# A change to a kernel

A Trainium2 kernel in raw Bass. Each change is traced through the code before it is run; then its result is given, and at the end why.

## The inputs

The reference program's inputs, by name, type and shape:

~~~text
x: float32 [3125, 256]
src: int32 [50000]
dst: int32 [50000]
edge_weight1: float32 [50000, 1]
L0_gnn_mW1: float32 [513, 256]
L0_gnn_mb1: float32 [256]
L0_gnn_ln_g: float32 [256]
L0_gnn_ln_b: float32 [256]
L0_gnn_mW2: float32 [256, 256]
L0_gnn_mb2: float32 [256]
L0_gnn_uW1: float32 [512, 256]
L0_gnn_ub1: float32 [256]
L0_gnn_uW2: float32 [256, 256]
L0_gnn_ub2: float32 [256]
L0_mix_Wqkv: float32 [1536, 256]
L0_mix_Wout: float32 [256, 512]
L0_mix_bout: float32 [256]
L0_ffn_gamma: float32 [256]
L0_ffn_beta: float32 [256]
L0_ffn_Wr: float32 [256, 8]
L0_ffn_br: float32 [8]
L0_ffn_W1: float32 [8, 256, 512]
L0_ffn_b1: float32 [8, 512]
L0_ffn_W2: float32 [8, 512, 256]
L0_ffn_b2: float32 [8, 256]
~~~

## The kernel

This version passes the check below. Parts that the changes do not touch are left out, as marked.

~~~python
import concourse.bass as bass
from concourse import mybir
from contextlib import ExitStack
F32 = mybir.dt.float32
F32R = mybir.dt.float32r
F16 = mybir.dt.float16
I32 = mybir.dt.int32
U32 = mybir.dt.uint32
U16 = mybir.dt.uint16
ALU = mybir.AluOpType
ACT = mybir.ActivationFunctionType
AX = mybir.AxisListType
EPS = 1e-5
ROUND = 12582912.0
RSQRT_MAGIC = 1597463007
class Steps:
    def __init__(self, engine, semaphore):
        self.engine, self.semaphore, self.count, self.turns = engine, semaphore, 0, None
    def did(self, instruction):
        instruction.then_inc(self.semaphore, 1)
        self.count += 1
    def join(self):
        self.engine.wait_ge(self.semaphore, self.count if self.turns is None else self.turns + self.count)
# ... lines 24 to 28 left out
def gps_layer(nc, x, src, dst, edge_weight1, mW1, mb1, ln_g, ln_b, mW2, mb2, uW1, ub1, uW2, ub2,
# ... lines 30 to 32 left out
    NP = 125
    NB = N // NP
    EC = E // NP
    KD = D // 128
    G = 2
# ... lines 38 to 46 left out
    UNITS = ((E + NB * GROUPS * (CHUNK - 1)) // CHUNK + NB * (UNIT_CHUNKS - 1)) // UNIT_CHUNKS
# ... lines 48 to 55 left out
    NE, _, HID = W1.shape
    HC = HID // 128
    TOPK = 2
    SLOT_TILES = (TOPK * N + NE * 127) // 128
    KT = TOPK * NB
# ... lines 61 to 68 left out
    with ctx:
        def sem(name):
            return ctx.enter_context(nc.semaphore(name))
# ... lines 72 to 76 left out
        def at(name, shape, dt, owner, byte=0):
            return nc.alloc_sbuf_tensor_at(name, shape, dt, offset=place[owner] + byte)
# ... lines 79 to 83 left out
        def inside(name, shape, dt, owner):
            t = at(name, shape, dt, owner, filled[owner])
            filled[owner] += nbytes(shape, dt)
            assert filled[owner] <= size_of[owner], (owner, name, filled[owner])
            return t
        NODE = NB * D * 4
# ... lines 90 to 100 left out
        res = at("res_t", [128, NB, D], F32, "res")
# ... lines 102 to 139 left out
        assert 2 * NODE >= 2 * GC * 4 * (128 + 4 * PLACES) + GC * 4 * PLACES
# ... lines 141 to 143 left out
        lane_e, place_e, dst_e, row_e = (at(n, [128, EC], F32, "work", 1600 * i)
                                         for i, n in enumerate(("lane_e_t", "place_e_t", "dst_e_t", "row_e_t")))
        w_hi_e, w_lo_e = (at(n, [128, EC], F32R, "work", 1600 * (4 + i)) for i, n in enumerate(("w_hi_e_t", "w_lo_e_t")))
        sort_sb = at("sort_sb_t", [128, GROUPS, RUNS, CHUNK, 4], F32, "edges")
        table_in = at("table_in_t", [128, LOADS, 512], F32, "work", 20480)
        bias_bc = at("bias_bc_t", [128, D], F32, "work", 32768)
        bout_bc = at("bout_bc_t", [128, D], F32, "work", 33792)
        wkv_nat = at("wkv_nat_t", [128, 2 * QC, D], F32, "work", 20480)
        wout_nat = at("wout_nat_t", [128, KD, NQ], F32, "work", 28672)
        dst_stage = [at(f"dst_stage{i}", [128, D], F32, "work", 1024 * i) for i in range(2)]
        kv_sq = at("kv_sq_t", [128, 2 * NQ], F32, "work", 2048)
        k_n = [at(f"k_n{i}", [128, NQ], F32, "work", 6144 + 2048 * i) for i in range(2)]
        v_n = [at(f"v_n{i}", [128, NQ], F32, "work", 10240 + 2048 * i) for i in range(2)]
        msg1 = at("msg1_t", [128, TURN, G, D], F32, "work")
        hotT = at("hotT_t", [128, 2, UE], F32R, "work", 20480)
        msg1n = at("msg1n_t", [128, 2, G, D], F32, "work", 22528)
        SPLIT = (KD * G - 1) * 128
        msg1T_hi = at("msg1T_hi_t", [128, 2, SPLIT], F32R, "work", 26624)
        msg1T_f = at("msg1T_f_t", [128, 2, 128], F32, "work", 29696)
        msg1T_lo = at("msg1T_lo_t", [128, 2, SPLIT], F32R, "weights")
        msg2 = at("msg2_t", [128, 2, G, D], F32, "work", 30720)
        aggT = [at(f"aggT{i}", [128, KD, 4, NP], F32, "work", 4096 * i) for i in range(2)]
        hidT = [at(f"hidT{i}", [128, KD, 4, NP], F32, "work", 8192 + 4096 * i) for i in range(2)]
        xm = at("xm_t", [128, NB, D], F32, "work")
        x2T = [at(f"x2T{i}", [128, KD, NP], F32, "work", NODE + 1024 * i) for i in range(2)]
        assert 8192 + 4096 * 2 <= NODE
        w1_sb = at("w1_sb_t", [128, NE, KD, HID], F32, "src_hi")
        b1_bc = at("b1_bc_t", [128, NE, HID], F32, "src_hi", 32768)
        w2_sb = at("w2_sb_t", [128, NE, HC, D], F32, "blocks")
        w2_rest = at("w2_rest_t", [128, NE, HC, D], F32R, "blocks")
        w2_lead = at("w2_lead_t", [128, NE, HC, D], F32R, "weights")
        b2_bc = at("b2_bc_t", [128, NE, D], F32, "blocks", 32768)
        slot_x = [at(f"slot_x{i}", [128, D], F32, "work", 1024 * i) for i in range(4)]
        slot_xT = [at(f"slot_xT{i}", [128, KD, 128], F32, "work", 4096 + 1024 * i) for i in range(2)]
        slot_h = [at(f"slot_h{i}", [128, HID], F32, "work", 6144 + 2048 * i) for i in range(2)]
        slot_hT = [at(f"slot_hT{i}", [128, HC, 128], F32R, "work", 10240 + 2048 * i) for i in range(2)]
        slot_hR = [at(f"slot_hR{i}", [128, HC, 128], F32R, "work", 24576 + 2048 * i) for i in range(2)]
        slot_y = [at(f"slot_y{i}", [128, D], F32, "work", 14336 + 1024 * i) for i in range(2)]
        slot_z = [at(f"slot_z{i}", [128, D], F32, "work", 16384 + 1024 * i) for i in range(2)]
        sum_a = at("sum_a_t", [128, N * D // 128], F32, "res")
        sum_b = at("sum_b_t", [128, N * D // 128], F32, "work")
        BATCH = 5
        tile_hot = at("tile_hot", [128, 2, BATCH, SLOT_TILES], F32, "work", NODE + 4480)
        tile_val = at("tile_val", [128, 2, BATCH, 2, SLOT_TILES], F32, "work", NODE)
        w = lambda n, s, t=F32: inside(n, s, t, "weights")
# ... lines 189 to 191 left out
        hot = at("hot_t", [128, TURN, G, 128], F32R, "weights", filled["weights"])
        wkvT = w("wkvT", [128, KD, 2 * NQ])
        wq_nat = w("wq_nat", [128, QC, D])
        ident_r = at("ident_r", [128, 128], F32R, "weights", filled["weights"] - 2048)
        w2_hi = at("w2_hi_t", [128, KD, D], F32R, "weights", filled["weights"])
# ... lines 197 to 207 left out
        earlier = s("earlier", [128, 128])
        ones = s("ones", [128, 128])
# ... lines 210 to 219 left out
        logit0 = s("logit0", [128, NE])
        eps2_col = s("eps2_col", [128, 1])
# ... lines 222 to 224 left out
        meanvar = s("meanvar", [128, NB, 2])
        rstd = s("rstd", [128, NB])
# ... lines 227 to 230 left out
        wmean = at("wmean", [128, KD * 2 * HEADS], F32, "work", 15360)
        lb_bc = at("lb_bc_t", [128, KD, 128], F32, "work", 17408)
        shift = at("shift_t", [128, D], F32, "work", 18432)
        beta_bc = at("beta_bc_t", [128, KD, 128], F32, "work", 14336)
# ... lines 235 to 240 left out
        nw_t = s("nw_t", [128, 2, G])
        place["w2c_raw"], size_of["w2c_raw"], filled["w2c_raw"] = place["weights"] + 4096, 2048, 0
        e = lambda n, sh, t=F32: inside(n, sh, t, "w2c_raw")
        est = e("est", [128, TURN, G, 6])
        emv = e("emv", [128, TURN, G, 2])
        nw_y = e("nw_y", [128, TURN, G])
        nw_b = e("nw_b", [128, TURN, G])
        nw_v = e("nw_v", [128, 2, G])
        nw_s = e("nw_s", [128, 2, G])
# ... lines 250 to 257 stand in the diff
        top_e = at("top_e", [128, NB, 8], U32, "edges", 6400)
        top_f = inside("top_f", [128, TOPK, NB], F32, "late")
        slot_i = inside("slot_i", [128, TOPK, NB], I32, "late")
# ... lines 261 to 267 stand in the diff
        e_til = inside("e_til", [128, NE], F32, "late")
        e_end = inside("e_end", [128, NE], F32, "late")
        e_le = at("e_le", [1, SLOT_TILES, NE], F32, "edges", 0)
        tile_f = inside("tile_f", [1, SLOT_TILES], F32, "late")
        tile_e = inside("tile_e", [1, SLOT_TILES], I32, "late")
        lane_hot = inside("lane_hot", [128, 2, BATCH, 128], F32, "late")
        slot_q = inside("slot_q", [128, 2, KT], I32, "late")
        lane_f = inside("lane_f", [128, KT], F32, "late")
        slot_t = inside("slot_t", [128, KT], F32, "late")
        from_row = inside("from_row", [128, SLOT_TILES], I32, "late")
        to_row = inside("to_row", [128, SLOT_TILES], I32, "late")
        no_token = inside("no_token", [128, SLOT_TILES], F32, "late")
        gate = inside("gate", [128, SLOT_TILES + 2], F32, "late")
        gate_now = inside("gate_now", [128, 4], F32, "late")
        ps = ctx.enter_context(nc.psum_tensor("ps", [128, 8, 512], F32))
        def bank(b, n=512, rows=128, first=0):
            return ps[0:rows, b, first:first + n]
        edges_in, x_in, mw1_in, bw_in = sem("edges_in"), sem("x_in"), sem("mw1_in"), sem("bw_in")
        wmix_in, small_in, upd_w_in, uw1_in = sem("wmix_in"), sem("small_in"), sem("upd_w_in"), sem("uw1_in")
        zeros_out, recs_in = sem("zeros_out"), sem("recs_in")
        consts, fills, sort_consts = sem("consts"), sem("fills"), sem("sort_consts")
        dve_step, act_step, pool_step = sem("dve_step"), sem("act_step"), sem("pool_step")
        wT_ps, wT_sb = sem("wT_ps"), sem("wT_sb")
        src_in, onehot_ok, place_ps, placed, prep_ps, prep_ok = (sem(n) for n in (
# ... lines 292 to 294 left out
        reached_ok, sort_in, sort_ps, sort_ok, chunk_ps, chunk_ok = (sem(n) for n in (
            "reached_ok", "sort_in", "sort_ps", "sort_ok", "chunk_ps", "chunk_ok"))
        scattered, table_ps = sem("scattered"), sem("table_ps")
        table_sb = sem("table_sb")
        var_ok, sd_ok, xn_ok, xnT_ps, xnT_sb = sem("var_ok"), sem("sd_ok"), sem("xn_ok"), sem("xnT_ps"), sem("xnT_sb")
        pads_ok, tab_ps, tab_sb, dst_sb = sem("pads_ok"), sem("tab_ps"), sem("tab_sb"), sem("dst_sb")
        dst_out = [sem(f"dst_out{i}") for i in range(2)]
        kv_ps, sq_sb, v_sb, ss_ok, kvsd_ok, kn_ok, dots_ps = (sem(n) for n in (
            "kv_ps", "sq_sb", "v_sb", "ss_ok", "kvsd_ok", "kn_ok", "dots_ps"))
        wrg_ok, router_ps, logit0_ok, hpre_ps, mixed_ps, mixed_ok, hpre_sb = (sem(n) for n in (
            "wrg_ok", "router_ps", "logit0_ok", "hpre_ps", "mixed_ps", "mixed_ok", "hpre_sb"))
        wkv_centered, diag_ok, mixP_ps, mixP_sb, mixG_ps, mixG_sb = (sem(n) for n in (
            "wkv_centered", "diag_ok", "mixP_ps", "mixP_sb", "mixG_ps", "mixG_sb"))
        row_in = [sem(f"row_in{k}") for k in range(TURN)]
        hot_ready, hotT_ps, hotT_sb, pre_ps, pre_sb, msg1_sb, msg1n_sb = (sem(n) for n in (
            "hot_ready", "hotT_ps", "hotT_sb", "pre_ps", "pre_sb", "msg1_sb", "msg1n_sb"))
        hot_weight, rstd_ok, newton_step = sem("hot_weight"), sem("rstd_ok"), sem("newton_step")
        msg1T_ps, msg1T_sb, msg1T_lo_sb, w2_split, msg2_ps, msg2_sb, sum_ps, sum_sb = (sem(n) for n in (
            "msg1T_ps", "msg1T_sb", "msg1T_lo_sb", "w2_split", "msg2_ps", "msg2_sb", "sum_ps", "sum_sb"))
        aggT_ps, aggT_sb, hid_ps, hid_pre, hid_sb, upd_ps, x2_ok = (sem(n) for n in (
            "aggT_ps", "aggT_sb", "hid_ps", "hid_pre", "hid_sb", "upd_ps", "x2_ok"))
        var2_ok, sd2_ok, rstd2_ok, xm_ok, x2T_ps, x2T_sb, logit_ps = (sem(n) for n in (
# ... lines 317 to 322 stand in the diff
        slot_in = [sem(f"slot_in{k}") for k in range(4)]
        added = [sem(f"added{i}") for i in range(2)]
        total_zero, gate_ok, sz_sb = sem("total_zero"), sem("gate_ok"), sem("sz_sb")
        sum_in, sum_ok = [sem(f"sum_in{g}") for g in range(5)], sem("sum_ok")
        sxT_ps, sxT_sb, sh_ps, sh_pre, sh_sb, shT_ps, shT_lead, shT_sb, sy_ps, sy_sb = (sem(n) for n in (
            "sxT_ps", "sxT_sb", "sh_ps", "sh_pre", "sh_sb", "shT_ps", "shT_lead", "shT_sb", "sy_ps", "sy_sb"))
        w2_lead_ok, w2_rest_ok = sem("w2_lead_ok"), sem("w2_rest_ok")
        stored = sem("stored")
# ... lines 331 to 333 left out
        CH = [list(range(t, min(t + 4, NB))) for t in range(0, NB, 4)]
        LAST = UNITS + 9
        PEEL = (UNITS // TURN - 1) * TURN
        def here(m, count):
            return not isinstance(m, int) or 0 <= m < count
# ... lines 339 to 346 left out
        def after(engine, semaphore, count):
            if not isinstance(count, int) or count > 0:
                engine.wait_ge(semaphore, count)
# ... lines 350 to 374 left out
        def flat(t):
# ... lines 376 to 379 left out
        def _(sp):
# ... lines 381 to 386 left out
            sp.dma_start(res[0:NP], x.rearrange("(p t) d -> p t d", p=NP)).then_inc(x_in, 16)
# ... lines 388 to 430 left out
            sp.dma_start(totals[0][0:N].rearrange("(p t) d -> p t d", p=NP), res[0:NP]).then_inc(total_in, 16)
            for i in range(2):
                sp.wait_ge(added[i], 8 * SLOT_TILES)
            for g in range(5):
                F = slice(PART * g, PART * (g + 1))
                sp.dma_start(sum_a[:, F], flat(totals[0])[:, F]).then_inc(sum_in[g], 16)
            for g in range(5):
                F = slice(PART * g, PART * (g + 1))
                sp.wait_ge(sum_ok, g + 1)
                sp.dma_start(flat(out)[:, F], sum_a[:, F]).then_inc(stored, 16)
            sp.wait_ge(stored, 80)
        @block.gpsimd
        def _(pool):
# ... lines 444 to 459 left out
            pool.memset(eps2_col[:], EPS * EPS).then_inc(consts, 1)
# ... lines 461 to 509 left out
            def edge_group(i, turn=TURN):
                for k in range(turn):
                    half = k // HALF
                    if k % HALF == 0:
                        some = min(HALF, turn - k)
                        for q in range(k, k + some):
                            after(pool, row_in[q], 32 * i)
                        st.did(pool.tensor_copy(stage_idx[:, half, 0:G * some],
                                                recs[:, bass.ds(G * (TURN * i + k), G * some), 0]))
                        st.join()
                    after(pool, msg1n_sb, TURN * (i - 1) + k + 1)
# ... lines 521 to 531 left out
                st.enter(i, 2, 2 + TURN)
                edge_group(i)
            st.leave(UNITS // TURN - 2)
            if UNITS % TURN:
# ... lines 536 to 545 stand in the diff
                               xm[0:NP, 5 * g:5 * g + 5, :]).then_inc(xm_out, 16)
            def fetch(n):
                if n < SLOT_TILES:
                    after(pool, sxT_ps, n - 3)
                    pool.indirect_dma_start(
                        out=slot_x[n % 4][:], out_offset=None, in_=xm_table,
                        in_offset=bass.IndirectOffsetOnAxis(from_row[:, n:n + 1], 0)).then_inc(slot_in[n % 4], 16)
            AHEAD = 8
# ... lines 554 to 558 left out
            for n in range(SLOT_TILES):
                pool.wait_ge(sz_sb, n + 1)
                after(pool, added[n % 2], 16 * (n // 2))
# ... lines 562 to 566 left out
        def _(pe):
            def turn(out_, in_, rows):
                return pe.transpose(out_, in_, ident[0:rows, 0:rows])
# ... lines 570 to 728 left out
            pe.wait_ge(hpre_sb, len(CH))
            blk = {}
            def edge_step(n, k):
# ... lines 732 to 782 left out
                if here(m_, UNITS):
# ... lines 784 to 788 left out
                    m.then_inc(sum_ps, 1)
# ... lines 790 to 793 left out
            def turn_sums(c):
                if c >= 1:
                    pe.wait_ge(aggT_sb, c)
                for k in range(KD):
                    for i, t in enumerate(CH[c]):
                        m = turn(bank(k, NP, first=i * NP), agg[0:NP, t, k * 128:k * 128 + 128], NP)
                m.then_inc(aggT_ps, 1)
            def hidden(c):
# ... lines 802 to 804 left out
                for f in range(KD):
                    for k in range(KD):
                        m = pe.matmul(bank(2 + f, len(CH[c]) * NP), uw1_sb[:, KD + k, f * 128:f * 128 + 128],
                                      aggT[c % 2][:, k, 0:len(CH[c]), :], start=(k == 0), stop=(k == KD - 1))
                m.then_inc(hid_ps, 1)
            def turn_x2(t):
                pe.wait_ge(x2_ok, t + 1)
                if t >= 1:
                    pe.wait_ge(x2T_sb, t)
                for k in range(KD):
                    m = turn(bank(6, NP, first=k * NP), res[0:NP, t, k * 128:k * 128 + 128], NP)
# ... lines 816 to 821 stand in the diff
                m.then_inc(logit_ps, 1)
            turn_sums(0)
            hidden(0)
            for c, blocks in enumerate(CH):
                if c + 1 < len(CH):
# ... lines 827 to 829 left out
                for i, t in enumerate(blocks):
                    if t >= 2:
                        pe.wait_ge(x2_ok, t - 1)
                    for f in range(KD):
                        m = pe.matmul(bank(4 + t % 2, D, rows=NP), hidT[c % 2][:, f, i, :], uw2_sb[:, f, :],
# ... lines 835 to 837 left out
                        turn_x2(t - 1)
                    if t >= 2:
                        route(t - 2)
            turn_x2(NB - 1)
# ... lines 842 to 850 stand in the diff
                    m = pe.matmul(bank(5, 2 * SLOT_TILES), lane_hot[0:NP, g % 2, c, :],
                                  tile_val[0:NP, g % 2, c].rearrange("p v s -> p (v s)"),
# ... lines 853 to 859 stand in the diff
                load_experts(mybir.EngineType.PE, ex, n, k)
                m_ = n
                if here(m_, SLOT_TILES):
                    pe.wait_ge(sxT_sb, m_ + 1)
                    after(pe, sh_pre, m_ - 1)
# ... lines 865 to 870 left out
                if here(m_, SLOT_TILES):
                    pe.wait_ge(slot_in[(k + 1) % 4], 16 * ((m_ - (k + 1) % 4) // 4) + 16 if isinstance(m_, int)
                               else (m_ - (k + 1) % 4) * 4 + 16)
                    after(pe, sxT_sb, m_)
# ... lines 875 to 878 left out
                if here(m_, SLOT_TILES):
                    pe.wait_ge(sh_sb, m_ + 1)
                    after(pe, shT_sb, m_ - 1)
                    for c in range(HC):
                        m = turn(bank(3 + (k + 1) % 2, 128, first=c * 128),
                                 slot_h[(k + 1) % 2][:, c * 128:c * 128 + 128], 128)
                    m.then_inc(shT_ps, 1)
# ... lines 886 to 891 stand in the diff
                        pe.matmul(bank(5 + k % 2, D), slot_hT[k % 2][:, c, :], w(w2_lead, c), start=(c == 0), stop=False)
                        pe.matmul(bank(5 + k % 2, D), slot_hT[k % 2][:, c, :], w(w2_rest, c), start=False, stop=False)
                        m = pe.matmul(bank(5 + k % 2, D), slot_hR[k % 2][:, c, :], w(w2_lead, c), start=False,
                                      stop=(c == HC - 1))
                    m.then_inc(sy_ps, 1)
            steps(pe, slots_step, -1, SLOT_TILES + 2, 2, SLOT_TILES // 4 - 1, 4)
        def stage_dst(act, t):
# ... lines 899 to 901 left out
            act.activation(dst_stage[t % 2][0:NP, :], bank(4 + t % 2, D, rows=NP), ACT.Copy).then_inc(dst_sb, 1)
        @block.scalar
        def _(act):
            A = act.activation
            act.wait_ge(wT_ps, 1)
            A(wkvT[:, 0, :], ps[:, 4:6, :].rearrange("p a n -> p (a n)"), ACT.Copy).then_inc(wT_sb, 1)
            act.wait_ge(wT_ps, 2)
            A(wkvT[:, 1, :], ps[:, 2:4, :].rearrange("p a n -> p (a n)"), ACT.Copy).then_inc(wT_sb, 1)
            act.wait_ge(wT_ps, 3)
            A(woutT[:].rearrange("p j n -> p (j n)"), ps[:, 0:2, :].rearrange("p a n -> p (a n)"), ACT.Copy)\
# ... lines 912 to 914 left out
            def reach(g):
                if g >= 2:
                    act.wait_ge(chunk_ps, g - 1)
                A(reached[0:NB + 1, g % 2], run_of[0:NB + 1], ACT.Sign, bias=group_o[0:NB + 1, g:g + 1]).then_inc(act_step, 1)
# ... lines 919 to 930 left out
            A(rstd[0:NP], meanvar[0:NP, :, 1], ACT.Sqrt, bias=eps_col[0:NP, :]).then_inc(sd_ok, 1)
# ... lines 932 to 938 left out
            for t in range(NB):
# ... lines 940 to 943 left out
                A(kv_sq[0:NP, :], ps[0:NP, b:b + 2, :].rearrange("p a n -> p (a n)"), ACT.Square).then_inc(sq_sb, 1)
                if t >= 2:
                    act.wait_ge(dots_ps, t - 1)
                A(v_n[t % 2][0:NP, :], ps[0:NP, b + 1, :], ACT.Copy).then_inc(v_sb, 1)
                act.wait_ge(ss_ok, t + 1)
                A(kv_ss[0:NP, :], kv_ss[0:NP, :], ACT.Sqrt, bias=eps_col[0:NP, :], scale=1.0 / HD).then_inc(kvsd_ok, 1)
# ... lines 950 to 952 left out
            for c in range(KD):
                act.wait_ge(mixG_ps, c + 1)
                A(mixG[:, c, :], bank(2 + c, D), ACT.Copy, scale=1.0 / N).then_inc(mixG_sb, 1)
# ... lines 956 to 968 left out
            def edge_step(n, k):
                m_ = n - 6
                if here(m_, UNITS):
# ... lines 972 to 974 left out
                    A(msg1T_f[:, k % 2], bank(3 + k % 2, 128, first=SPLIT), ACT.Copy).then_inc(msg1T_sb, 1)
                m_ = n - 5
                kk = (k - 5) % TURN
                if here(m_, UNITS):
                    act.wait_ge(rstd_ok, m_ // 2 + 1 if isinstance(m_, int) else pairs + (k - 5) // 2 + 1)
                    after(act, msg1T_ps, m_ - 1)
                    for j in range(G):
                        m = A(msg1n[:, (k + 1) % 2, j, :], msg1[:, kk, j, :], ACT.Identity,
                              bias=nw_b[:, kk, j:j + 1], scale=nw_y[:, kk, j:j + 1])
# ... lines 984 to 991 left out
                if here(m_, UNITS):
                    act.wait_ge(hotT_ps, m_ + 1)
                    after(act, pre_ps, m_ - 1)
                    A(hotT[0:HR, (k + 1) % 2, :], bank(0, UE, rows=HR), ACT.Copy).then_inc(hotT_sb, 1)
                if here(n, UNITS):
                    act.wait_ge(pre_sb, n + 1)
                    v = msg1[:, k].rearrange("p j n -> p (j n)")
                    A(v, v, ACT.Silu).then_inc(msg1_sb, 1)
# ... lines 1000 to 1008 left out
            def copy_sums(c):
# ... lines 1010 to 1012 left out
                A(aggT[c % 2][:, :, 0:len(CH[c]), :].rearrange("p k i n -> p k (i n)"), ps[:, 0:2, 0:len(CH[c]) * NP],
                  ACT.Copy).then_inc(aggT_sb, 1)
            def copy_x2(t):
                act.wait_ge(x2T_ps, t + 1)
# ... lines 1017 to 1022 stand in the diff
                    copy_sums(c + 1)
                act.wait_ge(hid_pre, c + 1)
                v = hidT[c % 2][:, :, 0:len(blocks), :]
                A(v, v, ACT.Silu).then_inc(hid_sb, 1)
# ... lines 1027 to 1039 stand in the diff
            for e in range(NE):
                A(w2_lead[:, e], w2_sb[:, e], ACT.Copy).then_inc(w2_lead_ok, 1)
            def slots_step(n, k):
                m_ = n - 3
                if here(m_, SLOT_TILES):
                    act.wait_ge(sy_sb, m_ + 1)
                    if k == 1:
                        after(act, gate_ok, n // 4 if isinstance(n, int) else group)
                    after(act, added[(k + 1) % 2], 8 * (m_ - (k + 1) % 2))
                    A(slot_z[(k + 1) % 2][:], slot_y[(k + 1) % 2][:], ACT.Copy,
                      scale=gate_now[:, (k + 3) % 4:(k + 3) % 4 + 1]).then_inc(sz_sb, 1)
                m_ = n + 1
                if here(m_, SLOT_TILES):
                    act.wait_ge(sxT_ps, m_ + 1)
                    after(act, sh_ps, m_ - 1)
                    for c in range(KD):
                        m = A(slot_xT[(k + 1) % 2][:, c, :], bank(0, 128, first=c * 128), ACT.Identity,
                              bias=beta_col[:, c:c + 1], scale=gamma_col[:, c:c + 1])
                    m.then_inc(sxT_sb, 1)
                m_ = n - 1
                if here(m_, SLOT_TILES):
                    act.wait_ge(shT_ps, m_ + 1)
                    after(act, sy_ps, m_ - 1)
                    A(slot_hT[(k + 1) % 2][:].rearrange("p c n -> p (c n)"), bank(3 + (k + 1) % 2), ACT.Copy)\
                        .then_inc(shT_lead, 1)
                if here(n, SLOT_TILES):
                    act.wait_ge(sh_pre, n + 1)
                    A(slot_h[k % 2][:], slot_h[k % 2][:], ACT.Gelu).then_inc(sh_sb, 1)
# ... lines 1068 to 1077 left out
            for g in range(5):
                F = slice(PART * g, PART * (g + 1))
                act.dma_start(sum_b[:, F], flat(totals[1])[:, F]).then_inc(sum_in[g], 16)
        @block.vector
        def _(dve):
            st = Steps(dve, dve_step)
            def step(ins):
                st.did(ins)
                st.join()
# ... lines 1087 to 1111 left out
            dve.tensor_copy(nw_t[B, 0, 0:1], group_k[B, 0:1]).then_inc(prep_ok, 1)
# ... lines 1113 to 1116 left out
            dve.tensor_copy(nw_t[B, 0, 0:1], unit_n[B]).then_inc(prep_ok, 1)
# ... lines 1118 to 1130 left out
            dve.scalar_tensor_tensor(group_d[C], units.broadcast_to([NB + 1, GROUPS]), float(UNIT_CHUNKS), group_c[C],
                                     ALU.mult, ALU.add).then_inc(prep_ok, 1)
            step(dve.tensor_tensor(unit_e[B], units[B], unit_n[B], ALU.add))
            dve.tensor_scalar(unit_le[B], iota[B, 0:UNITS], unit_e[B], None, ALU.is_ge).then_inc(prep_ok, 1)
            for b in range(NB):
                dve.wait_ge(place_ps, b + 1)
                after(dve, placed, b)
                dve.copy_predicated(place_f[R], onehot[R, b, :].bitcast(U16), bank(b % 4, EC, rows=NP)).then_inc(placed, 1)
                if b == 4:
                    dve.wait_ge(prep_ps, RUNS_D_PS)
                    step(dve.tensor_copy(group_n[C], bank(7, GROUPS, rows=NB + 1, first=352)))
                    dve.tensor_copy(nw_t[C, 0, 0:1], group_n[C, 0:1]).then_inc(prep_ok, 1)
                    dve.wait_ge(prep_ps, UNITS_PS)
                    step(dve.tensor_scalar(unit_blk[:], bank(6, UNITS, rows=1), float(NB - 1), None, ALU.min))
                    dve.memset(nw_t[:], 1.0).then_inc(prep_ok, 1)
# ... lines 1146 to 1182 left out
            dve.memset(nw_t[:], 0.0).then_inc(wrg_ok, 1)
# ... lines 1184 to 1192 left out
            dve.memset(nw_t[:], 0.0).then_inc(logit0_ok, 1)
            step(dve.memset(xnT[:, :, :, NP:128], 0.0))
            dve.memset(nw_t[:], 0.0).then_inc(pads_ok, 1)
# ... lines 1196 to 1205 left out
            dve.tensor_copy(nw_t[R, 0, 0:1], meanvar[R, 0, 0:1]).then_inc(var_ok, 1)
# ... lines 1207 to 1210 left out
            for t in range(NB):
                dve.tensor_scalar(xn[R, t, :], res[R, t, :], meanvar[R, t, 0:1], rstd[R, t:t + 1],
                                  ALU.subtract, ALU.mult).then_inc(xn_ok, 1)
# ... lines 1214 to 1222 left out
            dve.tensor_tensor(heads, heads, wmean[:].unsqueeze(2).broadcast_to([128, KD * 2 * HEADS, HD]),
                              ALU.subtract).then_inc(wkv_centered, 1)
            dve.wait_ge(upd_w_in, 48)
            step(dve.tensor_tensor(bias_bc[:], bias_bc[:], bout_bc[:], ALU.add))
            for t in range(NB):
# ... lines 1228 to 1239 left out
                dve.tensor_tensor(k_n[t % 2][R].rearrange("p (h d) -> p h d", d=HD),
                                  ps[R, b, :].rearrange("p (h d) -> p h d", d=HD),
                                  kv_rs[R].unsqueeze(2).broadcast_to([NP, HEADS, HD]), ALU.mult).then_inc(kn_ok, 1)
# ... lines 1243 to 1251 left out
            for t in range(NB):
                dve.wait_ge(mixed_ps, t + 1)
                dve.tensor_tensor(res[R, t, :], res[R, t, :], bank(t % 2, D, rows=NP), ALU.add).then_inc(mixed_ok, 1)
# ... lines 1255 to 1283 left out
            def edge_step(n, k, turn_rows):
# ... lines 1285 to 1290 left out
                if here(m_, UNITS):
                    after(dve, sum_ps, m_ - TURN + 1)
                    rows = recs[:, bass.ds(G * m_, G), 1:2]
                    dve.tensor_tensor(hot[:, kk, :, 0:NP], iota[:, 1:NP + 1].unsqueeze(1).broadcast_to([128, G, NP]),
                                      rows.broadcast_to([128, G, NP]), ALU.is_equal).then_inc(hot_ready, 1)
# ... lines 1296 to 1301 left out
                if here(m_, UNITS):
                    dve.wait_ge(sum_ps, m_ + 1)
                    after(dve, sum_sb, m_)
                    a = agg[0:NP, bass.ts(blk[k], 1), :].rearrange("p a n -> p (a n)")
                    dve.tensor_tensor(a, a, bank(7, D, rows=NP), ALU.add).then_inc(sum_sb, 1)
# ... lines 1307 to 1340 left out
            step(dve.tensor_tensor(w2_lo[:], w2c[:], w2_hi[:].bitcast(F32), ALU.subtract))
# ... lines 1342 to 1354 left out
            def add_hidden(c):
                blocks = CH[c]
# ... lines 1357 to 1359 left out
                for f in range(KD):
                    m = dve.tensor_tensor(hidT[c % 2][:, f, 0:len(blocks), :],
                                          bank(2 + f, len(blocks) * NP).rearrange("p (i n) -> p i n", n=NP),
                                          xnT[:, blocks[0]:blocks[0] + len(blocks), f, 0:NP], ALU.add)
# ... lines 1364 to 1369 stand in the diff
            for c, blocks in enumerate(CH):
# ... lines 1371 to 1376 stand in the diff
                        dve.wait_ge(x2_ok, t)
                        if t >= 2:
                            st.join()
# ... lines 1380 to 1403 stand in the diff
                st.did(dve.tensor_copy(top_f[R, k, :], top_e[R, :, k]))
# ... lines 1405 to 1429 stand in the diff
                                   AX.X, ALU.add))
            flat_i = slot_i[R].rearrange("p k t -> p (k t)")
            step(dve.tensor_copy(flat_i, slot_f[R].rearrange("p k t -> p (k t)")))
            st.did(dve.tensor_scalar(slot_q[R, 0], flat_i, 127, None, ALU.bitwise_and))
            st.did(dve.tensor_scalar(slot_q[R, 1], flat_i, 7, None, ALU.logical_shift_right))
            st.join()
            st.did(dve.tensor_copy(lane_f[R], slot_q[R, 0]))
            st.did(dve.tensor_copy(slot_t[R], slot_q[R, 1]))
            dve.wait_ge(exp_ok, 1)
# ... lines 1439 to 1445 stand in the diff
                    dve.wait_ge(list_read, g - 1)
                C = slice(BATCH * g, BATCH * g + BATCH)
                wide = lambda v, n: v[R, C].unsqueeze(2).broadcast_to([NP, BATCH, n])
                dve.tensor_tensor(lane_hot[R, g % 2], iota[R, 0:128].unsqueeze(1).broadcast_to([NP, BATCH, 128]),
                                  wide(lane_f, 128), ALU.is_equal).then_inc(list_ok, 1)
                step(dve.tensor_tensor(tile_hot[R, g % 2], wide(slot_t, SLOT_TILES),
                                       iota[R, 0:SLOT_TILES].unsqueeze(1).broadcast_to([NP, BATCH, SLOT_TILES]),
                                       ALU.is_equal))
                for v, value in enumerate((token, wgt_m)):
                    dve.tensor_tensor(tile_val[R, g % 2, :, v], tile_hot[R, g % 2], wide(value, SLOT_TILES), ALU.mult)                       .then_inc(list_ok, 1)
            step(dve.tensor_tensor(e_le[:], e_end[0:1].unsqueeze(1).broadcast_to([1, SLOT_TILES, NE]),
                                   iota[0:1, 0:SLOT_TILES].unsqueeze(2).broadcast_to([1, SLOT_TILES, NE]), ALU.is_le))
# ... lines 1458 to 1461 left out
            dve.wait_ge(list_read, KT // BATCH)
            listed = bank(5, 2 * SLOT_TILES)
            st.did(dve.tensor_scalar(from_row[:], listed[:, 0:SLOT_TILES], -1.0, 0.0, ALU.add, ALU.max))
            step(dve.tensor_scalar(no_token[:], listed[:, 0:SLOT_TILES], 0.0, spare_row[:], ALU.is_equal, ALU.mult))
# ... lines 1466 to 1470 left out
            for e in range(NE):
                dve.wait_ge(w2_lead_ok, e + 1)
                dve.tensor_tensor(w2_rest[:, e], w2_sb[:, e], w2_lead[:, e].bitcast(F32), ALU.subtract).then_inc(w2_rest_ok, 1)
# ... lines 1474 to 1476 left out
            def slots_step(n, k):
# ... lines 1478 to 1486 left out
                if here(m_, SLOT_TILES):
                    dve.wait_ge(shT_lead, m_ + 1)
                    after(dve, sy_ps, m_ - 1)
                    flat = lambda t: t[(k + 1) % 2][:].rearrange("p c n -> p (c n)")
# ... lines 1491 to 1527 left out
~~~

## The check

Each version is built for the chip and then run in the instruction-level simulator with its race detector on. The run must end, and the outputs must be finite and agree with the reference within bounds. A version can fail by a data race, a semaphore race, a deadlock, NaN or inf, wrong values, a read of memory that it has not written, or a refusal by the build. The simulator fills memory that was never written with NaN and refuses most reads of bytes that still belong to an earlier tile. The race detector takes semaphore waits and drains, with what follows from them, as order. Queue order serves between TensorE's matmuls and transposes, except in the row-tile case below; on another engine it does not order a compute instruction's write after an earlier compute instruction's read, whatever the distance. It also counts as data races, when nothing orders them, two engines on one PSUM bank and 32-partition quadrant, reads included; two matmuls from different row tiles of one tiling mode into one bank and quadrant; and two Pool instructions in which different Q7 cores both read or both write the same 16 partitions, the cores being counted from each operand's start partition. A wait on an engine's compute instruction covers its earlier compute instructions. Most reads of SBUF or PSUM bytes last written under another tensor's name are refused, padding included.

## Change 1, to the kernel above

~~~diff
--- before.py
+++ after.py
@@ -250,8 +250,10 @@
         nw_1 = e("nw_1", [128, 2, G])
         nw_2 = e("nw_2", [128, 2, G])
         nw_i = e("nw_i", [128, 2, G], I32)
+        row_n = at("row_n", [128, NE], F32, "edges", 1600)
+        row_0 = at("row_0", [128, NE], F32, "edges", 1632)
+        minus_half = at("minus_half", [128, 4], F32, "edges", 1664)
         hot_k = at("hot_k", [128, NE, KT], F32, "edges")
-        hot_c = at("hot_c", [128, NE, KT], F32, "edges", 1600)
         hot_p = at("hot_p", [128, NE, KT], F32, "edges", 3200)
         logits = at("logits", [128, NB, NE], F32, "edges", 4800)
         top_v = at("top_v", [128, NB, NE], F32, "edges", 5600)
@@ -261,7 +263,7 @@
         slot_f = inside("slot_f", [128, TOPK, NB], F32, "late")
         wgt = inside("wgt", [128, TOPK, NB], F32, "late")
         wtmp = inside("wtmp", [128, NB], F32, "late")
-        nbias = inside("nbias", [128, NB], F32, "late")
+        nbias = at("nbias", [128, NB], F32, "edges", 1696)
         e_cum = inside("e_cum", [128, NE], F32, "late")
         e_cnt = inside("e_cnt", [128, NE], F32, "late")
         e_int = inside("e_int", [128, NE], I32, "late")
@@ -317,6 +319,7 @@
             "var2_ok", "sd2_ok", "rstd2_ok", "xm_ok", "x2T_ps", "x2T_sb", "logit_ps"))
         gap_ok, exp_ok, hotk_ok, route_ps, tile_ok = (sem(n) for n in (
             "gap_ok", "exp_ok", "hotk_ok", "route_ps", "tile_ok"))
+        logit_ok = sem("logit_ok")
         token_ok, xm_out, total_in, list_ok, list_read, list_ps, rows_ok = (sem(n) for n in (
             "token_ok", "xm_out", "total_in", "list_ok", "list_read", "list_ps", "rows_ok"))
         w1_in, w2_in = sem("w1_in"), sem("w2_in")
@@ -536,10 +539,16 @@
                 edge_group(UNITS // TURN, UNITS % TURN)
             for m in range(UNITS - LATER, UNITS):
                 edge_weights(m, m % TURN)
+            pool.wait_ge(sum_ps, UNITS)
+            pool.memset(minus_half[:], -0.5).then_inc(token_ok, 1)
             pool.iota(token[:], [[0, TOPK], [1, NB]], base=1, channel_multiplier=NB,
                       allow_small_or_imprecise_dtypes=True).then_inc(token_ok, 1)
             pool.iota(spare_row[:], [[0, 1]], base=N + 1, channel_multiplier=1,
                       allow_small_or_imprecise_dtypes=True).then_inc(token_ok, 1)
+            for c in range(len(CH)):
+                T = slice(CH[c][0], CH[c][-1] + 1)
+                pool.wait_ge(var2_ok, c + 1)
+                pool.tensor_tensor(rstd[0:NP, T], rstd[0:NP, T], minus_half[0:NP, 0:len(CH[c])], ALU.pow).then_inc(sd2_ok, 1)
             for g in range(5):
                 pool.wait_ge(xm_ok, 5 * (g + 1))
                 pool.dma_start(xm_table.rearrange("(p t) d -> p t d", p=NP)[:, 5 * g:5 * g + 5, :],
@@ -816,6 +825,7 @@
                 m.then_inc(x2T_ps, 1)
             def route(t):
                 pe.wait_ge(x2T_sb, t + 1)
+                after(pe, logit_ok, t)
                 for k in range(KD):
                     m = pe.matmul(bank(7, NE, rows=NP, first=t * NE), x2T[t % 2][:, k, :], wrc[:, k, :],
                                   start=(k == 0), stop=(k == KD - 1))
@@ -842,9 +852,9 @@
             route(NB - 2)
             route(NB - 1)
             pe.wait_ge(hotk_ok, 1)
-            flat = hot_k[0:NP].rearrange("p e m -> p (e m)")
-            pe.matmul(bank(3, NE * KT, rows=NP), earlier[0:NP, 0:NP], flat, start=True, stop=True)
-            pe.matmul(bank(4, NE * KT, rows=NP), ones[0:NP, 0:NP], flat, start=True, stop=True).then_inc(route_ps, 1)
+            pe.matmul(bank(3, NE, rows=NP), earlier[0:NP, 0:NP], row_n[0:NP, :], start=True, stop=True)
+            pe.matmul(bank(3, NE, rows=NP, first=NE), ones[0:NP, 0:NP], row_n[0:NP, :], start=True, stop=True)\
+              .then_inc(route_ps, 1)
             for g in range(KT // BATCH):
                 pe.wait_ge(list_ok, 3 * (g + 1))
                 for c in range(BATCH):
@@ -853,7 +863,6 @@
                                   start=(g == 0 and c == 0), stop=(g == KT // BATCH - 1 and c == BATCH - 1))
                 m.then_inc(list_read, 1)
             pe.wait_ge(w1_in, 16 * (NE + 1))
-            pe.wait_ge(w2_rest_ok, NE)
             pe.wait_ge(tile_ok, 1)
             ex = {}
             def slots_step(n, k):
@@ -886,6 +895,8 @@
                 m_ = n - 2
                 if here(m_, SLOT_TILES):
                     pe.wait_ge(shT_sb, m_ + 1)
+                    if isinstance(m_, int) and m_ == 0:
+                        pe.wait_ge(w2_rest_ok, NE)
                     after(pe, sy_sb, m_ - 1)
                     w = lambda t, c: t[:, bass.ts(ex["late", k], 1), c, :].rearrange("p a n -> p (a n)")
                     for c in range(HC):
@@ -1017,6 +1028,11 @@
                 if t >= 2:
                     act.wait_ge(logit_ps, t - 1)
                 A(x2T[t % 2][:].rearrange("p k n -> p (k n)"), bank(6, KD * NP), ACT.Copy).then_inc(x2T_sb, 1)
+            def copy_xm(c):
+                act.wait_ge(rstd2_ok, c + 1)
+                for t in CH[c]:
+                    A(xm[0:NP, t, :], res[0:NP, t, :], ACT.Identity, bias=nbias[0:NP, t:t + 1], scale=rstd[0:NP, t:t + 1])\
+                        .then_inc(xm_ok, 1)
             copy_sums(0)
             for c, blocks in enumerate(CH):
                 if c + 1 < len(CH):
@@ -1027,13 +1043,11 @@
                 for t in blocks:
                     if t >= 1:
                         copy_x2(t - 1)
+                if c >= 2:
+                    copy_xm(c - 2)
             copy_x2(NB - 1)
-            act.wait_ge(var2_ok, 1)
-            A(rstd[0:NP], meanvar[0:NP, :, 1], ACT.Sqrt, bias=eps2_col[0:NP, :], scale=1.0 + EPS).then_inc(sd2_ok, 1)
-            act.wait_ge(rstd2_ok, 1)
-            for t in range(NB):
-                A(xm[0:NP, t, :], res[0:NP, t, :], ACT.Identity, bias=nbias[0:NP, t:t + 1], scale=rstd[0:NP, t:t + 1])\
-                    .then_inc(xm_ok, 1)
+            copy_xm(len(CH) - 2)
+            copy_xm(len(CH) - 1)
             act.wait_ge(gap_ok, 1)
             A(wtmp[0:NP], wtmp[0:NP], ACT.Exp).then_inc(exp_ok, 1)
             act.wait_ge(w2_in, 16 * (NE + 1))
@@ -1364,6 +1378,28 @@
                     if f == 0:
                         st.did(m)
                 m.then_inc(hid_pre, 1)
+            def raw_logits(t):
+                if t >= 0:
+                    dve.wait_ge(logit_ps, t + 1)
+                    dve.tensor_copy(logits[R, t, :], bank(7, NE, rows=NP, first=t * NE)).then_inc(logit_ok, 1)
+            def spread_of(c):
+                T = slice(CH[c][0], CH[c][-1] + 1)
+                st.join()
+                dve.tensor_scalar(rstd[R, T], meanvar[R, T, 1], 1.0 + EPS, EPS * EPS, ALU.mult, ALU.add).then_inc(var2_ok, 1)
+            def pick(c):
+                blocks, n = CH[c], len(CH[c])
+                T = slice(blocks[0], blocks[-1] + 1)
+                dve.wait_ge(sd2_ok, c + 1)
+                dve.wait_ge(logit_ok, blocks[-1] + 1)
+                dve.scalar_tensor_tensor(nbias[R, T], meanvar[R, T, 0], -1.0, rstd[R, T], ALU.mult, ALU.mult)\
+                   .then_inc(rstd2_ok, 1)
+                step(dve.tensor_tensor(logits[R, T], logits[R, T], rstd[R, T].unsqueeze(2).broadcast_to([NP, n, NE]), ALU.mult))
+                step(dve.tensor_tensor(logits[R, T], logits[R, T], logit0[R].unsqueeze(1).broadcast_to([NP, n, NE]), ALU.add))
+                for t in blocks:
+                    st.did(dve.max(top_v[R, t, :], logits[R, t, :]))
+                st.join()
+                for t in blocks:
+                    st.did(dve.max_index(top_e[R, t, :], top_v[R, t, :], logits[R, t, :]))
             dve.wait_ge(mixed_ok, NB)
             dve.wait_ge(hpre_sb, len(CH))
             add_hidden(0)
@@ -1371,6 +1407,7 @@
                 if c + 1 < len(CH):
                     add_hidden(c + 1)
                 for t in blocks:
+                    raw_logits(t - 3)
                     dve.wait_ge(upd_ps, t + 1)
                     dve.tensor_tensor(res[R, t, :], res[R, t, :], bank(4 + t % 2, D, rows=NP), ALU.add).then_inc(x2_ok, 1)
                     if t >= 1:
@@ -1380,24 +1417,20 @@
                         st.did(dve.bn_stats(stats[R, t - 1, :], res[R, t - 1, :]))
                         if t >= 2:
                             st.did(dve.bn_aggr(meanvar[R, t - 2, :], stats[R, t - 2, :]))
+                if c >= 2:
+                    pick(c - 2)
+                if c >= 1:
+                    spread_of(c - 1)
             dve.wait_ge(x2_ok, NB)
             step(dve.bn_stats(stats[R, NB - 1, :], res[R, NB - 1, :]))
             for t in (NB - 2, NB - 1):
                 st.did(dve.bn_aggr(meanvar[R, t, :], stats[R, t, :]))
             st.join()
-            dve.tensor_copy(nw_t[R, 0, 0:1], meanvar[R, 0, 0:1]).then_inc(var2_ok, 1)
-            dve.wait_ge(sd2_ok, 1)
-            step(dve.reciprocal(rstd[R], rstd[R]))
-            dve.scalar_tensor_tensor(nbias[R], meanvar[R, :, 0], -1.0, rstd[R], ALU.mult, ALU.mult).then_inc(rstd2_ok, 1)
-            dve.wait_ge(logit_ps, NB)
-            step(dve.tensor_tensor(logits[R], bank(7, NB * NE, rows=NP).rearrange("p (t e) -> p t e", e=NE),
-                                   rstd[R].unsqueeze(2).broadcast_to([NP, NB, NE]), ALU.mult))
-            step(dve.tensor_tensor(logits[R], logits[R], logit0[R].unsqueeze(1).broadcast_to([NP, NB, NE]), ALU.add))
-            for t in range(NB):
-                st.did(dve.max(top_v[R, t, :], logits[R, t, :]))
-            st.join()
-            for t in range(NB):
-                st.did(dve.max_index(top_e[R, t, :], top_v[R, t, :], logits[R, t, :]))
+            spread_of(len(CH) - 1)
+            for t in range(NB - 3, NB):
+                raw_logits(t)
+            pick(len(CH) - 2)
+            pick(len(CH) - 1)
             st.join()
             dve.tensor_tensor(wtmp[R], top_v[R, :, 1], top_v[R, :, 0], ALU.subtract).then_inc(gap_ok, 1)
             for k in range(TOPK):
@@ -1405,25 +1438,22 @@
             st.join()
             step(dve.tensor_tensor(hot_k[R], top_f[R].rearrange("p k t -> p (k t)").unsqueeze(1).broadcast_to([NP, NE, KT]),
                                    iota[R, 0:NE].unsqueeze(2).broadcast_to([NP, NE, KT]), ALU.is_equal))
-            dve.tensor_copy(nw_t[R, 0, 0:1], hot_k[R, 0, 0:1]).then_inc(hotk_ok, 1)
+            hk = hot_k[R].rearrange("p e m -> p (e m)")
+            hp = hot_p[R].rearrange("p e m -> p (e m)")
+            step(dve.tensor_tensor_scan(hp, hk, hk, 0.0, ALU.add, ALU.bypass))
+            st.did(dve.tensor_copy(row_n[R, 0:1], hot_p[R, 0:1, KT - 1]))
+            step(dve.tensor_tensor(row_n[R, 1:NE], hot_p[R, 1:NE, KT - 1], hot_p[R, 0:NE - 1, KT - 1], ALU.subtract))
+            dve.tensor_copy(nw_t[R, 0, 0:1], row_n[R, 0:1]).then_inc(hotk_ok, 1)
+            step(dve.scalar_tensor_tensor(row_0[R], hot_p[R, :, KT - 1], 1.0, row_n[R], ALU.add, ALU.subtract))
             dve.wait_ge(route_ps, 1)
-            hc = hot_c[R].rearrange("p e m -> p (e m)")
-            step(dve.tensor_copy(hc, bank(4, NE * KT, rows=NP)))
-            hp = hot_p[R].rearrange("p e m -> p (e m)")
-            step(dve.tensor_tensor_scan(hp, hc, hc, 0.0, ALU.add, ALU.bypass))
-            step(dve.tensor_copy(e_cum[R], hot_p[R, :, KT - 1]))
-            step(dve.tensor_copy(e_cnt[R, 0:1], e_cum[R, 0:1]))
-            step(dve.tensor_tensor(e_cnt[R, 1:NE], e_cum[R, 1:NE], e_cum[R, 0:NE - 1], ALU.subtract))
-            step(dve.tensor_tensor(e_cum[R], e_cum[R], e_cnt[R], ALU.subtract))
-            step(dve.tensor_scalar(e_cnt[R], e_cnt[R], 127.0, None, ALU.add))
+            step(dve.tensor_scalar(e_cnt[R], bank(3, NE, rows=NP, first=NE), 127.0, None, ALU.add))
             step(dve.tensor_copy(e_int[R], e_cnt[R]))
             step(dve.tensor_scalar(e_int[R], e_int[R], 7, None, ALU.logical_shift_right))
             step(dve.tensor_copy(e_til[R], e_int[R]))
             step(dve.tensor_tensor_scan(e_end[R], e_til[R], e_til[R], 0.0, ALU.add, ALU.bypass))
             step(dve.tensor_tensor(e_til[R], e_end[R], e_til[R], ALU.subtract))
-            step(dve.scalar_tensor_tensor(e_cum[R], e_til[R], 128.0, e_cum[R], ALU.mult, ALU.subtract))
-            step(dve.tensor_tensor(hp, hp, hc, ALU.subtract))
-            step(dve.tensor_tensor(hp, hp, bank(3, NE * KT, rows=NP), ALU.add))
+            step(dve.scalar_tensor_tensor(e_cum[R], e_til[R], 128.0, bank(3, NE, rows=NP), ALU.mult, ALU.add))
+            step(dve.tensor_tensor(e_cum[R], e_cum[R], row_0[R], ALU.subtract))
             step(dve.tensor_tensor(hot_p[R], hot_p[R], e_cum[R].unsqueeze(2).broadcast_to([NP, NE, KT]), ALU.add))
             step(dve.tensor_tensor(hot_p[R], hot_p[R], hot_k[R], ALU.mult))
             step(dve.tensor_reduce(slot_f[R].rearrange("p k t -> p (k t)"), hot_p[R].rearrange("p e m -> p m e"),
@@ -1439,7 +1469,7 @@
             step(dve.tensor_scalar(wgt[R, 0, :], wtmp[R], 1.0, None, ALU.add))
             step(dve.reciprocal(wgt[R, 0, :], wgt[R, 0, :]))
             step(dve.tensor_tensor(wgt[R, 1, :], wgt[R, 0, :], wtmp[R], ALU.mult))
-            dve.wait_ge(token_ok, 2)
+            dve.wait_ge(token_ok, 3)
             wgt_m = wgt[:].rearrange("p k t -> p (k t)")
             for g in range(KT // BATCH):
                 if g >= 2:
~~~

### Trace

**Step 1. The hunks in order.**
- Tensors: `hot_c` goes. `row_n`, `row_0`, `minus_half` arrive in "edges" at 1600, 1632, 1664. `nbias` moves to "edges" 1696.
- Semaphore `logit_ok` is new.
- Pool: a memset of `minus_half` after `sum_ps`, then one in-place `pow` on `rstd` per chunk, from `var2_ok` to `sd2_ok`.
- PE `route`: waits on `logit_ok`. The routing matmuls shrink to NE columns, both in bank 3. The `w2_rest_ok` wait moves into `slots_step`.
- ACT: `copy_xm(c)` per chunk. The single Sqrt goes.
- DVE: `raw_logits`, `spread_of` and `pick` are spread over the chunk loop. The slot arithmetic uses row counts. `token_ok` is now awaited at 3.

**Step 2. Sizes.** `xm[0:NP, 5 * g:5 * g + 5, :]` with five groups gives NB = 25. `logits` spans 4800 to 5600, so NB·NE·4 = 800 and NE = 8. KT = 50, and `hot_k` is 8·50·4 = 1600 bytes. CH has seven chunks: 0-3, 4-7, ..., 20-23, and [24] alone. N = 3125, and SLOT_TILES = (6250 + 1016)//128 = 56.

**Step 3. Overlaps in "edges".** `row_n` is 1600-1632, `row_0` 1632-1664, `minus_half` 1664-1680, `nbias` 1696-1796. `hot_p` starts at 3200. `e_le` takes bytes 0 to 1792 of partition 0, so it covers all four new places. Does its write come after their readers? ACT's reads of `nbias` precede its Exp, and DVE has `dve.wait_ge(exp_ok, 1)` before the lists. PE's read of `row_n` is covered by `route_ps`, and Pool's reads of `minus_half` by `sd2_ok`. DVE's own reads are joined by steps. All are ordered.

**Step 4. Bank 7 between `route` and `raw_logits`.** PE runs route(t) after `logit_ok` ≥ t, which means DVE has read column group t-1. DVE reads t after `logit_ps` ≥ t+1. The two alternate, so PE never writes the bank while DVE reads it. A later `start=True` clears bits in the bank and leaves data alone, as the Trainium skill's PSUM page states.

**Step 5. Does that alternation deadlock?** At DVE trip t = 10, raw_logits(7) needs route(7), which PE issues in its trip 9 after turn_x2(8). That needs `x2_ok` ≥ 9, given by DVE trip 8. Route(7) also needs `logit_ok` ≥ 7, given by raw_logits(6) in DVE trip 9 before its `upd_ps` wait. At the end, raw_logits(22), (23), (24) follow the loop while PE issues route(23) and route(24). No cycle appears.

ACT's copy_xm(c-2) waits for `rstd2_ok` ≥ c-1, given by pick(c-2) at the end of DVE's chunk c. By then ACT has already done the copy_x2 calls that chunk needs. That closes too.

**Step 6. Pool's memset before its first pow.** Pool writes `minus_half`, runs two iotas, waits `var2_ok` ≥ 1, and reads `minus_half`. Does anything besides queue order tie the read to the write? The memset increments `token_ok`, which Pool never awaits, and DVE awaits it only at the end. The first spread_of does not wait on Pool. From the second pow on, DVE's pick(0) has waited on `sd2_ok`. For the first pow only queue order and two intervening instructions remain. Memset and pow split partitions over the same cores, and the Trainium skill's GPSIMD page has each core start N+1 after finishing its own share of N. The check's stated limit on queue order names a write after a read, while this is a read after a write. It stays a possible race.

**Step 7. Which variances are ready when `spread_of(c)` runs?** The loop calls `spread_of(c - 1)` at the end of chunk c, reading `meanvar[R, T, 1]` for all of chunk c-1. Trip t issues `bn_stats(stats[R, t - 1, :]...)` and `bn_aggr(meanvar[R, t - 2, :]...)`.
- c = 1: the last t is 7, so aggregates up to 5 exist; spread_of(0) needs 0-3. Ready.
- c = 3: the last t is 15, aggregates to 13; spread_of(2) needs 8-11. Ready.
- c = 6: the only t is 24, aggregates to 22; spread_of(5) needs 20-23. Entry 23 is missing.

The lines that produce entry 23 come after the loop: `for t in (NB - 2, NB - 1): st.did(dve.bn_aggr(...))`. So `rstd[R, 23]` is computed from an earlier `meanvar[R, 23, 1]`.

**Step 8. What does that read return?** `meanvar` holds the first normalisation's statistics: `xn` is made from `meanvar[R, t, 0:1]` for every t. The bytes are therefore finite and under the same name, so the read is neither refused nor NaN. Is it a race with the later bn_aggr(23)? `step(dve.bn_stats(stats[R, NB - 1, :], ...))` lies between with a join, and a wait on that instruction covers the earlier spread_of. It is ordered, and merely too early.

**Step 9. Is it repaired later?** `spread_of(len(CH) - 1)` covers only block 24. pick(5) runs after the loop, so its `nbias` combines the new mean with the `rstd` of the old variance. Block 23's `xm` and its logits are scaled by the old deviation of x instead of that of x after the mix and the update. All 125 rows of that block carry a wrong scale into the router weights and the experts, on every schedule.

**Step 10. Remaining places.** Slots: `hot_p` is an inclusive scan, and `row_0` is the expert's base in the row plus 1. So hot_p − row_0 + earlier rows + 128·tile start gives the slot. Two single matmuls in bank 3 use disjoint columns, and nothing accumulates across them. Each VectorE instruction there takes one PSUM input. The Trainium skill does not say whether Pool takes pow. The helper `steps`, which decides whether n = 2 is an integer for the moved `w2_rest_ok` wait, is left out.

**Step 11. Weighing.** The stale variance of block 23 is certain on every schedule and gives finite wrong numbers. The unjoined memset is a possible race and would be reported earlier if the detector counts it. The forecast is wrong values.

Verdict before the run: it gives wrong values (chance of passing: 7 in 100).

### Result

The version failed with a data race.

~~~text
RaceCondition: Single-core race (core 0)
READ(minus_half_212) without proper synchronization with prior op WRITE(minus_half_212) which is Pool instruction #1084, but this READ is only synchronized with Pool instructions through #1083.
Prior Instruction I-1319 :  PL Memset wait:S[sum_ps]>=224 out=[dt.float32@minus_half_212_set:[[4, 128], [1, 4]]] mode=Const constant=3204448256  update:S[token_ok]++1
Current Instruction I-1323 :  PL TensorTensor wait:S[var2_ok]>=1 out=[dt.float32@rstd_185_set:[[25, 125], [1, 4]]] in=[dt.float32@rstd_185_set:[[25, 125], [1, 4]], dt.float32@minus_half_212_set:[[4, 125], [1, 4]]] op=AluOpType.pow  update:S[sd2_ok]++1
~~~

## Trying a fix

Step 6 found this: Pool's TensorTensor I-1323 reads `minus_half` synchronized only through Pool #1083, while Memset I-1319 is #1084. The repair tried here is a Pool wait on the memset's `token_ok` increment. Steps 7 to 9's early `spread_of` is mended too, as is an overlap of `xm` with `aggT`.

~~~diff
--- before.py
+++ after.py
@@ -542,4 +542,5 @@
             pool.wait_ge(sum_ps, UNITS)
             pool.memset(minus_half[:], -0.5).then_inc(token_ok, 1)
+            pool.wait_ge(token_ok, 1)
             pool.iota(token[:], [[0, TOPK], [1, NB]], base=1, channel_multiplier=NB,
                       allow_small_or_imprecise_dtypes=True).then_inc(token_ok, 1)
@@ -1044,9 +1045,7 @@
                     if t >= 1:
                         copy_x2(t - 1)
-                if c >= 2:
-                    copy_xm(c - 2)
             copy_x2(NB - 1)
-            copy_xm(len(CH) - 2)
-            copy_xm(len(CH) - 1)
+            for c in range(len(CH)):
+                copy_xm(c)
             act.wait_ge(gap_ok, 1)
             A(wtmp[0:NP], wtmp[0:NP], ACT.Exp).then_inc(exp_ok, 1)
@@ -1420,5 +1419,5 @@
                 if c >= 2:
                     pick(c - 2)
-                if c >= 1:
+                if 1 <= c < len(CH) - 1:
                     spread_of(c - 1)
             dve.wait_ge(x2_ok, NB)
@@ -1427,4 +1426,5 @@
                 st.did(dve.bn_aggr(meanvar[R, t, :], stats[R, t, :]))
             st.join()
+            spread_of(len(CH) - 2)
             spread_of(len(CH) - 1)
             for t in range(NB - 3, NB):
~~~

The wait orders memset before pow, and both iota increments follow it. `spread_of(5)` now follows `bn_aggr` of block 23. `xm` blocks 0-15 share bytes 0-16384 with `aggT` and `hidT`, so their copies now follow `copy_x2(24)`, after every reader and writer of both. Counts of `var2_ok` and `xm_ok` stay. Left-out tenants of "edges" under the early `logits`, and `steps` around n = 2, remain the risk. Chance of passing: 75 in 100.

The patched version passed the check.

The pass confirms that the printed race is gone; the patched version was not run on a chip. The wait is a cure, since only the memset can have raised `token_ok` there. It is not the only repair: a drain, or another wait that covers the memset, would give the order too. The other two mends were never tested alone, so no run shows that either was needed. The patch gives up the overlap of `copy_xm` with the chunk loop, also for blocks 16 to 19, which lie past the bytes of `aggT` and `hidT`.

## Why change 1 failed

The deciding rule is the check's: waits and drains make order, and among compute instructions queue order serves only between TensorE's matmuls and transposes, except in the row-tile case. Before the change ACT's Sqrt and DVE's reciprocal made `rstd`, with `var2_ok` and `sd2_ok` between the engines, and no Pool instruction read a Pool-written constant here.

Harm on a chip is not settled. Both operands start at partition 0, so each core reads what it wrote itself, while the Trainium skill's GPSIMD page warns of reads of another core's partitions.

The trace in hindsight. Step 6 found the exact pair, then set it aside: "The check's stated limit on queue order names a write after a read, while this is a read after a write." Among compute instructions the check grants queue order to TensorE alone, so step 6's own finding of no wait settled the race. Step 11 then ranked it below block 23 as only "possible". A slip without effect: step 3 has `e_le` cover all four new places, but `nbias` ends at 1796, 4 bytes past the end of `e_le`.

The stale variance of steps 7 to 9 holds by the printed loop but no run showed it. The patched version lacks it: `spread_of(len(CH) - 2)` now follows the last `bn_aggr`.

No step checked which buffers share the bytes of `xm`. It lies in "work" from byte 0, 1024 bytes a block, over `aggT` and `hidT` at 0 to 16384. In the failing version ACT calls `copy_xm(0)` at the end of chunk 2, writing bytes 0 to 4096. In chunk 3 `copy_sums(4)` writes `aggT[0]` over the same bytes, before Pool's store, which stands after all seven `pow` turns. No run showed that fault either; the patched version makes every `copy_xm` call after `copy_x2(NB - 1)`.

To carry over. When an instruction on any engine but TensorE reads bytes that an earlier instruction of the same engine wrote, look for a wait or a drain, direct or through another engine, that covers the write, since among compute instructions this check lets queue order serve only between TensorE's matmuls and transposes, except in the row-tile case. When a write is moved earlier, list the buffers that share its bytes and are still in use.
